# A change to a kernel

A Trainium2 kernel in Tile for eight cores. Each change is traced through the code before it is run; then its result is given, and at the end why.

## The inputs

From the reference program:

~~~python
kernel_name = 'mk_seq_postln_d1_jaxref_r4_a7640d'
_drawn_inputs = setup_float32
def setup_float32(seed: int=0):
    np.random.seed(seed)
    _w = jnp.asarray
    def _L0_attn_setup():
        import jax, jax.numpy as jnp
        import numpy as np
        B, S, D, H = (2, 512, 512, 16)
        HD = D // H
        key = jax.random.key(0)
        kx, kq, kk, kv, ko = jax.random.split(key, 5)
        scale = 1.0 / np.sqrt(D)
        return {'x': jax.random.normal(kx, (B, S, D), dtype=jnp.float32), 'wq': jax.random.normal(kq, (D, D), dtype=jnp.float32) * scale, 'wk': jax.random.normal(kk, (D, D), dtype=jnp.float32) * scale, 'wv': jax.random.normal(kv, (D, D), dtype=jnp.float32) * scale, 'wo': jax.random.normal(ko, (D, D), dtype=jnp.float32) * scale}
    _L0_attn_in = _L0_attn_setup()
    def _L0_ffn_setup():
        import jax, jax.numpy as jnp
        import numpy as np
        RANK = 64
        SCALING = 1.0 / RANK
        TEMPERATURE = 1.0
        key = jax.random.key(0)
        k_x, k_a, k_b, k_w = jax.random.split(key, 4)
        B_, S, D = (4, 512, 512)
        E, R, O = (8, RANK, 512)
        x = jax.random.normal(k_x, (B_, S, D), dtype=jnp.float32)
        A = jax.random.normal(k_a, (E, R, D), dtype=jnp.float32) * (1.0 / np.sqrt(D))
        Bw = jax.random.normal(k_b, (E, O, R), dtype=jnp.float32) * 0.02
        Wr = jax.random.normal(k_w, (E, D), dtype=jnp.float32) * (1.0 / np.sqrt(D))
        br = jnp.zeros((E,), dtype=jnp.float32)
        return {'x': x, 'A': A, 'B': Bw, 'Wr': Wr, 'br': br}
    _L0_ffn_in = _L0_ffn_setup()
    _d = {'L0_attn_x': _L0_attn_in['x'], 'L0_attn_wq': _L0_attn_in['wq'], 'L0_attn_wk': _L0_attn_in['wk'], 'L0_attn_wv': _L0_attn_in['wv'], 'L0_attn_wo': _L0_attn_in['wo'], 'L0_ffn_A': _L0_ffn_in['A'], 'L0_ffn_B': _L0_ffn_in['B'], 'L0_ffn_Wr': _L0_ffn_in['Wr'], 'L0_ffn_br': _L0_ffn_in['br']}
    _x0 = _d['L0_attn_x']
    _d['L0_attn_x'] = jax.random.normal(jax.random.fold_in(jax.random.key(0), 1), (4, 1024, 512), dtype=_x0.dtype)
    del _x0
    return _d
def setup_float32(seed=0):
    import zlib
    import numpy as np
    out = dict(_drawn_inputs(seed))
    spreads = {'L0_ffn_br': (0.0, 0.8)}
    factors = {'L0_ffn_A': 8.0, 'L0_ffn_B': 8.0, 'L0_ffn_Wr': 8.0}
    for name, (base, spread) in spreads.items():
        noise = np.random.default_rng([zlib.crc32(name.encode()), seed]).standard_normal(out[name].shape)
        drawn = base * np.exp(spread * noise) if base else spread * noise
        out[name] = jnp.asarray(drawn.astype(out[name].dtype))
    for name, factor in factors.items():
        out[name] = (out[name] * factor).astype(out[name].dtype)
    return out
def setup_inputs():
    return {k: jnp.asarray(v).astype(jnp.bfloat16) for k, v in setup_float32(0).items()}
~~~

## The kernel

This version passes the check below.

~~~python
import concourse.bass as bass
import concourse.tile as tile
from concourse import mybir
from concourse.masks import make_identity
BF = mybir.dt.bfloat16
F32 = mybir.dt.float32
U32 = mybir.dt.uint32
ACT = mybir.ActivationFunctionType
OP = mybir.AluOpType
AX = mybir.AxisListType
GROUP = [list(range(8))]
NQB = 4
SHIFT = 56.0
def input_shard_spec():
    return {
        "L0_attn_x": (("core_a", "core_b"), None, None),
        "L0_attn_wq": ("hbm", None),
        "L0_attn_wk": ("hbm", None),
        "L0_attn_wv": ("hbm", None),
    }
def kernel(tc, ins, outs):
    from contextlib import ExitStack
    with ExitStack() as ctx:
        Kernel(tc, ins, outs, ctx).run()
class Kernel:
    def __init__(self, tc, ins, outs, ctx):
        self.tc, self.nc, self.ins, self.out = tc, tc.nc, ins, outs[0]
        self.per = ctx.enter_context(tc.sbuf_pool(name="per", bufs=1))
        self.wk = ctx.enter_context(tc.sbuf_pool(name="wk", bufs=2))
        self.pp = ctx.enter_context(tc.sbuf_pool(name="pp", bufs=24))
        self.ps = ctx.enter_context(tc.psum_pool(name="ps", bufs=3))
        self.pm = ctx.enter_context(tc.psum_pool(name="pm", bufs=2))
    def misc(self, shape, dt):
        return self.pm.tile(shape, dt, name="m", tag="m")
    def stile(self, shape, dt):
        return self.ps.tile(shape, dt, name="s", tag="s")
    def load(self):
        nc, per, ins = self.nc, self.per, self.ins
        x = ins["L0_attn_x"]
        self.xs = per.tile([128, 8, 512], BF, name="xs")
        self.wraw = {n: per.tile([128, 2, 512], BF, name="raw" + n) for n in ("wq", "wk", "wv")}
        xv = x[0, :, :].rearrange("(t p) d -> p t d", p=128)
        w = {n: ins["L0_attn_" + n][:, :].rearrange("(t p) d -> p t d", p=128) for n in ("wq", "wk", "wv")}
        nc.sync.dma_start(out=self.xs[:, 0:2, :], in_=xv[:, 0:2, :])
        nc.scalar.dma_start(out=self.wraw["wq"][:], in_=w["wq"])
        nc.sync.dma_start(out=self.xs[:, 2:4, :], in_=xv[:, 2:4, :])
        nc.scalar.dma_start(out=self.wraw["wk"][:], in_=w["wk"])
        nc.sync.dma_start(out=self.xs[:, 4:8, :], in_=xv[:, 4:8, :])
        nc.sync.dma_start(out=self.wraw["wv"][:], in_=w["wv"])
        self.ident = per.tile([128, 128], BF, name="ident")
        make_identity(nc, self.ident[:])
        pid = nc.partition_id()
        self.pid = pid
        self.half = pid % 2
        self.bat = pid // 2
        half = self.half
        self.xo = per.tile([128, 4, 512], BF, name="xo")
        xo_v = x[0, :, :].rearrange("(b h p) d -> h p b d", p=128, h=2)
        nc.sync.dma_start(out=self.xo[:], in_=xo_v[bass.ds(half, 1), :, :, :].rearrange("h p b d -> (h p) b d"))
        self.wos = per.tile([128, 4, 2, 256], BF, name="wos")
        wo_v = ins["L0_attn_wo"][:, :].rearrange("(t p) (h j) -> h p t j", p=128, h=2)
        nc.sync.dma_start(out=self.wos[:, :, 0, :], in_=wo_v[bass.ds(half, 1), :, :, :].rearrange("h p t j -> (h p) t j"))
        nc.sync.dma_start(out=self.wos[:, :, 1, :], in_=wo_v[bass.ds(1 - half, 1), :, :, :].rearrange("h p t j -> (h p) t j"))
        self.as_ = per.tile([128, 4, 512], BF, name="as_")
        nc.sync.dma_start(out=self.as_[:], in_=ins["L0_ffn_A"][:, :, :].rearrange("e r d -> (e r) d").rearrange("(t p) d -> p t d", p=128))
        self.bs = per.tile([128, 4, 8, 64], BF, name="bs")
        for t in range(4):
            nc.sync.dma_start(out=self.bs[:, t, :, :], in_=ins["L0_ffn_B"][:, t * 128 : (t + 1) * 128, :].rearrange("e p r -> p e r"))
        self.wrs = per.tile([8, 512], BF, name="wrs")
        nc.sync.dma_start(out=self.wrs[:], in_=ins["L0_ffn_Wr"][:, :])
        self.br = per.tile([128, 8], BF, name="br")
        brv = ins["L0_ffn_br"]
        nc.sync.dma_start(out=self.br[:], in_=bass.AP(brv, 0, [[0, 128], [1, 8]]) if not hasattr(brv, "partition_broadcast") else brv[:].partition_broadcast(128))
        self.xT = per.tile([128, 4, 1024], BF, name="xT")
        self.wT = {n: per.tile([128, 4, 256], BF, name=n + "T") for n in ("wq", "wk", "wv")}
        self.qT = per.tile([128, 2, 1024], BF, name="qT")
        self.kT = per.tile([128, 2, 1024], BF, name="kT")
        self.vA = per.tile([128, 8, 8, 33], BF, name="vA")
        nc.gpsimd.memset(self.vA[:, :, :, 32:33], 1.0)
        self.woT = per.tile([128, 4, 512], BF, name="woT")
        self.AT = per.tile([128, 4, 512], BF, name="AT")
        self.BT = per.tile([128, 4, 512], BF, name="BT")
        self.WrT = per.tile([128, 4, 8], BF, name="WrT")
        self.iota = per.tile([128, 8], F32, name="iota")
        nc.gpsimd.iota(self.iota[:], pattern=[[1, 8]], base=0, channel_multiplier=0, allow_small_or_imprecise_dtypes=True)
        self.shift = per.tile([128, 1], F32, name="shift")
        nc.gpsimd.memset(self.shift[:], -SHIFT)
        self.mhalf = per.tile([128, 1], F32, name="mhalf")
        nc.gpsimd.memset(self.mhalf[:], -0.5)
        self.ex = [per.tile([128, 8, 256], BF, name=f"ex{i}") for i in range(NQB)]
        self.ga = [per.tile([128, 8, 512], BF, name=f"ga{i}") for i in range(NQB)]
    def copy(self, eng, out, in_):
        if eng == "act":
            self.nc.scalar.copy(out, in_)
        else:
            self.nc.vector.tensor_copy(out, in_)
    def tx(self, tt, pool="m", eng="dve"):
        t = (self.misc if pool == "m" else self.stile)([128, 2, 4, 128], BF)
        for j in range(2):
            for dc in range(4):
                self.nc.tensor.transpose(t[:, j, dc, :], self.xs[:, tt + j, dc * 128 : dc * 128 + 128], self.ident[:])
        self.copy(eng, self.xT[:, :, tt * 128 : tt * 128 + 256].rearrange("p d (t j) -> p t d j", j=128), t[:])
    def tw(self, n, pool="m", eng="dve"):
        t = (self.misc if pool == "m" else self.stile)([128, 2, 4, 128], BF)
        for j in range(2):
            for ic in range(4):
                self.nc.tensor.transpose(t[:, j, ic, :], self.wraw[n][:, j, ic * 128 : ic * 128 + 128], self.ident[:])
        self.copy(eng, self.wT[n][:, :, :].rearrange("p i (t j) -> p t i j", j=128), t[:])
    def proj(self, n, hg, th, pool="m", eng="dve"):
        dst = self.qT if n == "wq" else self.kT
        t = (self.misc if pool == "m" else self.stile)([128, 512], F32)
        for ic in range(4):
            self.nc.tensor.matmul(t[:], lhsT=self.wT[n][:, ic, hg * 128 : hg * 128 + 128], rhs=self.xT[:, ic, th * 512 : th * 512 + 512], start=(ic == 0), stop=(ic == 3))
        self.copy(eng, dst[:, hg, th * 512 : th * 512 + 512], t[:])
    def vproj(self, cp):
        t = self.misc([128, 2, 256], F32)
        for j in range(2):
            c = 2 * cp + j
            for ic in range(4):
                self.nc.tensor.matmul(t[:, j, :], lhsT=self.xT[:, ic, c * 128 : c * 128 + 128], rhs=self.wT["wv"][:, ic, :], start=(ic == 0), stop=(ic == 3))
        self.copy("dve", self.vA[:, 2 * cp : 2 * cp + 2, :, 0:32], t[:].rearrange("p c (h d) -> p c h d", d=32))
    def late_t(self, which, jp):
        t = self.misc([128, 2, 4, 128], BF)
        for j in range(2):
            for ot in range(4):
                col = 2 * jp + j
                if which == "wo":
                    src = self.wos[:, ot, jp, j * 128 : j * 128 + 128]
                elif which == "A":
                    src = self.as_[:, ot, col * 128 : col * 128 + 128]
                else:
                    src = self.bs[:, ot, 2 * col : 2 * col + 2, :]
                self.nc.tensor.transpose(t[:, j, ot, :], src, self.ident[:])
        dst = {"wo": self.woT, "A": self.AT, "B": self.BT}[which]
        o = dst[:, 2 * jp : 2 * jp + 2, :].rearrange("p j (t o) -> p j t o", o=128)
        if which == "B":
            self.nc.vector.tensor_scalar(out=o, in0=t[:], scalar1=1.0 / 64.0, scalar2=None, op0=OP.mult)
        else:
            self.copy("dve", o, t[:])
    def wr_t(self):
        t = self.misc([128, 4, 8], BF)
        for dc in range(4):
            self.nc.tensor.transpose(t[:, dc, :], self.wrs[:, dc * 128 : dc * 128 + 128], self.ident[0:8, 0:8])
        self.copy("dve", self.WrT[:], t[:])
    def scores(self, qb, hg, cp):
        nc = self.nc
        s = [self.stile([128, 2, 2, 256], F32) for _ in range(2)]
        for ci in range(2):
            for h in range(4):
                c = 2 * cp + ci
                nc.tensor.matmul(
                    s[h // 2][:, h % 2, ci, :],
                    lhsT=self.kT[32 * h : 32 * h + 32, hg, c * 128 : c * 128 + 128],
                    rhs=self.qT[32 * h : 32 * h + 32, hg, qb * 256 : qb * 256 + 256],
                    start=True,
                    stop=True,
                )
        return s
    def exps(self, key, s):
        for u in range(2):
            p = self.pp.tile([128, 2, 2, 256], BF, name="p", tag="p")
            self.nc.scalar.activation(p[:], s[u][:], ACT.Exp, bias=self.shift[:])
            self.P[key + (u,)] = p
    def pv(self, qb, hg, half):
        nc = self.nc
        t = self.misc([128, 4, 33], F32)
        for h in range(4):
            for c in range(8):
                p = self.P[(qb, hg, c // 2, h // 2)]
                nc.tensor.matmul(
                    t[:, h, :],
                    lhsT=p[:, h % 2, c % 2, half * 128 : half * 128 + 128],
                    rhs=self.vA[:, c, hg * 4 + h, :],
                    start=(c == 0),
                    stop=(c == 7),
                )
        if hg == 0 and half == 0:
            self.at[qb] = self.wk.tile([128, 2, 8, 32], BF, name="at", tag="at")
        r = self.wk.tile([128, 4, 1], F32, name="r", tag="r")
        nc.vector.reciprocal(r[:], t[:, :, 32:33])
        nc.vector.tensor_tensor(
            out=self.at[qb][:, half, hg * 4 : hg * 4 + 4, :],
            in0=t[:, :, 0:32],
            in1=r[:].to_broadcast([128, 4, 32]),
            op=OP.mult,
        )
        if hg == 1 and half == 1:
            self.exchange(qb)
    def exchange(self, qb):
        nc, tc = self.nc, self.tc
        at = self.at[qb][:].rearrange("p t h d -> p t (h d)")
        own = self.wk.tile([128, 256], BF, name="own", tag="own")
        snd = self.wk.tile([128, 256], BF, name="snd", tag="snd")
        nc.vector.tensor_copy(snd[:], at[:, bass.ds(1 - self.half, 1), :].rearrange("p t d -> p (t d)"))
        nc.vector.tensor_copy(own[:], at[:, bass.ds(self.half, 1), :].rearrange("p t d -> p (t d)"))
        ex = self.ex[qb]
        with tc.collective(replica_groups=GROUP, shared_outs=[ex[:]], sems=1) as cc:
            inc = cc.remote_dma_broadcast_einops(ex[:], snd[:], remote_sem=cc.sems[0], repeat="R p f -> S p R f")
            cc.wait_inc(cc.sems[0], 16 if inc is None else inc, acquire=[ex[:]])
        self.own[qb] = own
    def post0(self, qb):
        nc = self.nc
        rcv = self.wk.tile([128, 256], BF, name="rcv", tag="rcv")
        exv = self.ex[qb][:].rearrange("p (a h) f -> p a h f", h=2)
        nc.vector.tensor_copy(rcv[:], exv[:, bass.ds(self.bat, 1), bass.ds(1 - self.half, 1), :].rearrange("p a t d -> p (a t d)"))
        t = self.misc([128, 4, 128], BF)
        for j in range(4):
            src = self.own[qb] if j < 2 else rcv
            nc.tensor.transpose(t[:, j, :], src[:, (j % 2) * 128 : (j % 2) * 128 + 128], self.ident[:])
        aT = self.wk.tile([128, 4, 128], BF, name="aT", tag="aT")
        self.copy("dve", aT[:], t[:])
        self.aT = aT
    def norm(self, y, out):
        nc = self.nc
        st = self.wk.tile([128, 6], F32, name="st", tag="st")
        mv = self.wk.tile([128, 2], F32, name="mv", tag="mv")
        rs = self.wk.tile([128, 2], F32, name="rs", tag="rs")
        nc.vector.bn_stats(st[:], y[:])
        nc.vector.bn_aggr(mv[:], st[:])
        nc.gpsimd.tensor_scalar(out=rs[:, 0:1], in0=mv[:, 1:2], scalar1=1e-5, scalar2=None, op0=OP.add)
        nc.gpsimd.tensor_tensor(out=rs[:, 1:2], in0=rs[:, 0:1], in1=self.mhalf[:], op=OP.pow)
        nc.vector.tensor_scalar(out=out, in0=y[:], scalar1=mv[:, 0:1], scalar2=rs[:, 1:2], op0=OP.subtract, op1=OP.mult)
    def post1(self, qb):
        nc = self.nc
        t = self.misc([128, 512], F32)
        for j in range(4):
            nc.tensor.matmul(t[:], lhsT=self.aT[:, j, :], rhs=self.woT[:, j, :], start=(j == 0), stop=(j == 3))
        y = self.wk.tile([128, 512], F32, name="y", tag="y")
        nc.vector.tensor_tensor(out=y[:], in0=t[:], in1=self.xo[:, qb, :], op=OP.add)
        self.x1 = self.wk.tile([128, 512], BF, name="x1", tag="x1")
        self.norm(y, self.x1[:])
    def post2(self, qb):
        nc = self.nc
        t = self.misc([128, 4, 128], BF)
        for j in range(4):
            nc.tensor.transpose(t[:, j, :], self.x1[:, j * 128 : j * 128 + 128], self.ident[:])
        self.x1T = self.wk.tile([128, 4, 128], BF, name="x1T", tag="x1T")
        self.copy("dve", self.x1T[:], t[:])
    def post3(self, qb):
        nc, wk = self.nc, self.wk
        lg = self.misc([128, 8], F32)
        for j in range(4):
            nc.tensor.matmul(lg[:], lhsT=self.x1T[:, j, :], rhs=self.WrT[:, j, :], start=(j == 0), stop=(j == 3))
        hp = self.misc([128, 512], F32)
        for j in range(4):
            nc.tensor.matmul(hp[:], lhsT=self.x1T[:, j, :], rhs=self.AT[:, j, :], start=(j == 0), stop=(j == 3))
        l = wk.tile([128, 8], F32, name="l", tag="l")
        mx = wk.tile([128, 8], F32, name="mx", tag="mx")
        ix = wk.tile([128, 8], U32, name="ix", tag="ix")
        ixf = wk.tile([128, 1], F32, name="ixf", tag="ixf")
        nm = wk.tile([128, 1], F32, name="nm", tag="nm")
        e = wk.tile([128, 8], F32, name="e", tag="e")
        se = wk.tile([128, 2], F32, name="se", tag="se")
        oh = wk.tile([128, 8, 1], F32, name="oh", tag="oh")
        nc.vector.tensor_tensor(out=l[:], in0=lg[:], in1=self.br[:], op=OP.add)
        nc.vector.max(mx[:], l[:])
        nc.vector.tensor_scalar(out=nm[:], in0=mx[:, 0:1], scalar1=-1.0, scalar2=None, op0=OP.mult)
        nc.scalar.activation(e[:], l[:], ACT.Exp, bias=nm[:], accum_out=se[:, 0:1])
        nc.vector.max_index(ix[:], mx[:], l[:])
        nc.vector.tensor_copy(ixf[:], ix[:, 0:1])
        nc.vector.reciprocal(se[:, 1:2], se[:, 0:1])
        nc.vector.tensor_scalar(out=oh[:, :, 0], in0=self.iota[:], scalar1=ixf[:], scalar2=se[:, 1:2], op0=OP.is_equal, op1=OP.mult)
        hm = wk.tile([128, 8, 64], BF, name="hm", tag="hm")
        nc.vector.tensor_tensor(out=hm[:], in0=hp[:].rearrange("p (e r) -> p e r", e=8), in1=oh[:].to_broadcast([128, 8, 64]), op=OP.mult)
        self.hm = hm
    def post4(self, qb):
        nc = self.nc
        hm = self.hm[:].rearrange("p e r -> p (e r)")
        t = self.misc([128, 4, 128], BF)
        for j in range(4):
            nc.tensor.transpose(t[:, j, :], hm[:, j * 128 : j * 128 + 128], self.ident[:])
        self.hT = self.wk.tile([128, 4, 128], BF, name="hT", tag="hT")
        self.copy("dve", self.hT[:], t[:])
    def post5(self, qb):
        nc, tc = self.nc, self.tc
        t = self.misc([128, 512], F32)
        for j in range(4):
            nc.tensor.matmul(t[:], lhsT=self.hT[:, j, :], rhs=self.BT[:, j, :], start=(j == 0), stop=(j == 3))
        y = self.wk.tile([128, 512], F32, name="y2", tag="y2")
        nc.vector.tensor_tensor(out=y[:], in0=t[:], in1=self.x1[:], op=OP.add)
        o = self.wk.tile([128, 512], BF, name="o", tag="o")
        self.norm(y, o[:])
        ga = self.ga[qb]
        with tc.collective(replica_groups=GROUP, shared_outs=[ga[:]], sems=1) as cc:
            inc = cc.remote_dma_broadcast_einops(ga[:], o[:], remote_sem=cc.sems[0], repeat="R p f -> S p R f")
            cc.wait_inc(cc.sems[0], 16 if inc is None else inc, acquire=[ga[:]])
        ov = self.out[:, :, :].rearrange("a (t h p) d -> t p a h d", p=128, h=2)
        for a in range(4):
            nc.sync.dma_start(out=ov[qb, :, a], in_=ga[:, 2 * a : 2 * a + 2, :])
    def run(self):
        tc = self.tc
        self.P, self.at, self.own = {}, {}, {}
        self.load()
        E = mybir.EngineType
        quads = [(qb, hg, cp) for qb in range(NQB) for hg in range(2) for cp in range(4)]
        timed = {}
        def at(k, cost, fn, *a):
            timed.setdefault(k, []).append((cost, lambda: fn(*a)))
        bg = []
        def add(cost, fn, *a, **kw):
            bg.append((cost, lambda: fn(*a, **kw)))
        add(1.06, self.proj, "wk", 0, 1)
        add(0.55, self.tw, "wv")
        add(1.06, self.proj, "wk", 1, 0)
        add(1.06, self.proj, "wq", 1, 0)
        add(1.06, self.proj, "wk", 1, 1)
        for cp in range(4):
            add(1.06, self.vproj, cp)
        for w in ("wo", "A", "B"):
            for jp in range(2):
                add(0.55, self.late_t, w, jp)
        add(0.3, self.wr_t)
        add(1.06, self.proj, "wq", 0, 1)
        add(1.06, self.proj, "wq", 1, 1)
        LAG = {0: 3, 1: 1, 2: 1, 3: 1}
        for qb in range(NQB):
            for hg in range(2):
                k0 = qb * 8 + hg * 4 + 4
                if qb == 0 and hg == 0:
                    k0 += 2
                for h in range(2):
                    at(k0 + h, 0.86, self.pv, qb, hg, h)
            for i, f in enumerate((self.post0, self.post1, self.post2, self.post3, self.post4, self.post5)):
                at(qb * 8 + 12 + i, 0.3 if i in (0, 2, 4) else 1.06, f, qb)
        with tc.manual_schedule(engines={E.PE, E.Activation}):
            self.tx(0, "s", "dve")
            self.tw("wq", "m", "act")
            self.tw("wk", "m", "act")
            self.tx(2, "s", "dve")
            self.proj("wk", 0, 0, "s", "dve")
            self.proj("wq", 0, 0, "m", "act")
            s = self.scores(*quads[0])
            self.tx(4, "m", "dve")
            self.tx(6, "m", "dve")
            for k, q in enumerate(quads):
                self.exps(q, s)
                if k + 1 < len(quads):
                    s = self.scores(*quads[k + 1])
                budget = 1.3
                for cost, fn in timed.pop(k, []):
                    fn()
                    budget -= cost
                while bg and budget > 0.2:
                    cost, fn = bg.pop(0)
                    fn()
                    budget -= cost
            for k in sorted(timed):
                for _, fn in timed[k]:
                    fn()
~~~

## The check

Each version is built for the chip and then run in the instruction-level simulator with its race detector on. The run must end, and the outputs must be finite and agree with the reference within bounds. A version can fail by a data race, a semaphore race, a deadlock, NaN or inf, wrong values, a read of memory that it has not written, or a refusal by the build. The simulator fills memory that was never written with NaN and refuses most reads of bytes that still belong to an earlier tile. Tile gives a tile its slot at its first write; tiles of one tag take their slots in the order in which the code first writes them, while other ready work may be reordered; a deadlock over slots is found when the kernel is built.

## Change 1, to the kernel above

~~~diff
--- before.py
+++ after.py
@@ -42,11 +42,16 @@
         xv = x[0, :, :].rearrange("(t p) d -> p t d", p=128)
         w = {n: ins["L0_attn_" + n][:, :].rearrange("(t p) d -> p t d", p=128) for n in ("wq", "wk", "wv")}
         nc.sync.dma_start(out=self.xs[:, 0:2, :], in_=xv[:, 0:2, :])
-        nc.scalar.dma_start(out=self.wraw["wq"][:], in_=w["wq"])
+        nc.scalar.dma_start(out=self.wraw["wk"][:, 0, :], in_=w["wk"][:, 0, :])
+        nc.scalar.dma_start(out=self.wraw["wq"][:, 0, :], in_=w["wq"][:, 0, :])
         nc.sync.dma_start(out=self.xs[:, 2:4, :], in_=xv[:, 2:4, :])
-        nc.scalar.dma_start(out=self.wraw["wk"][:], in_=w["wk"])
-        nc.sync.dma_start(out=self.xs[:, 4:8, :], in_=xv[:, 4:8, :])
+        nc.sync.dma_start(out=self.xs[:, 4:6, :], in_=xv[:, 4:6, :])
+        nc.sync.dma_start(out=self.xs[:, 6:8, :], in_=xv[:, 6:8, :])
+        nc.scalar.dma_start(out=self.wraw["wk"][:, 1, :], in_=w["wk"][:, 1, :])
+        nc.scalar.dma_start(out=self.wraw["wq"][:, 1, :], in_=w["wq"][:, 1, :])
         nc.sync.dma_start(out=self.wraw["wv"][:], in_=w["wv"])
+        self.zero = per.tile([128, 512], BF, name="zero")
+        nc.vector.memset(self.zero[:], 0.0)
         self.ident = per.tile([128, 128], BF, name="ident")
         make_identity(nc, self.ident[:])
         pid = nc.partition_id()
@@ -83,8 +88,6 @@
         self.WrT = per.tile([128, 4, 8], BF, name="WrT")
         self.iota = per.tile([128, 8], F32, name="iota")
         nc.gpsimd.iota(self.iota[:], pattern=[[1, 8]], base=0, channel_multiplier=0, allow_small_or_imprecise_dtypes=True)
-        self.shift = per.tile([128, 1], F32, name="shift")
-        nc.gpsimd.memset(self.shift[:], -SHIFT)
         self.mhalf = per.tile([128, 1], F32, name="mhalf")
         nc.gpsimd.memset(self.mhalf[:], -0.5)
         self.ex = [per.tile([128, 8, 256], BF, name=f"ex{i}") for i in range(NQB)]
@@ -94,24 +97,32 @@
             self.nc.scalar.copy(out, in_)
         else:
             self.nc.vector.tensor_copy(out, in_)
-    def tx(self, tt, pool="m", eng="dve"):
+    def tx(self, tt, pool="m", engs=("dve", "dve")):
         t = (self.misc if pool == "m" else self.stile)([128, 2, 4, 128], BF)
         for j in range(2):
             for dc in range(4):
                 self.nc.tensor.transpose(t[:, j, dc, :], self.xs[:, tt + j, dc * 128 : dc * 128 + 128], self.ident[:])
-        self.copy(eng, self.xT[:, :, tt * 128 : tt * 128 + 256].rearrange("p d (t j) -> p t d j", j=128), t[:])
-    def tw(self, n, pool="m", eng="dve"):
-        t = (self.misc if pool == "m" else self.stile)([128, 2, 4, 128], BF)
-        for j in range(2):
-            for ic in range(4):
-                self.nc.tensor.transpose(t[:, j, ic, :], self.wraw[n][:, j, ic * 128 : ic * 128 + 128], self.ident[:])
-        self.copy(eng, self.wT[n][:, :, :].rearrange("p i (t j) -> p t i j", j=128), t[:])
-    def proj(self, n, hg, th, pool="m", eng="dve"):
+        o = self.xT[:, :, tt * 128 : tt * 128 + 256].rearrange("p d (t j) -> p t d j", j=128)
+        if engs[0] == engs[1]:
+            self.copy(engs[0], o, t[:])
+        else:
+            for j in range(2):
+                self.copy(engs[j], o[:, j], t[:, j])
+    def tw(self, n, j, pool="m", eng="dve"):
+        t = (self.misc if pool == "m" else self.stile)([128, 4, 128], BF)
+        for ic in range(4):
+            self.nc.tensor.transpose(t[:, ic, :], self.wraw[n][:, j, ic * 128 : ic * 128 + 128], self.ident[:])
+        self.copy(eng, self.wT[n][:, :, j * 128 : j * 128 + 128], t[:])
+    def proj(self, n, hg, t0, nt, pool="m", eng="dve"):
         dst = self.qT if n == "wq" else self.kT
-        t = (self.misc if pool == "m" else self.stile)([128, 512], F32)
+        t = (self.misc if pool == "m" else self.stile)([128, nt], F32)
         for ic in range(4):
-            self.nc.tensor.matmul(t[:], lhsT=self.wT[n][:, ic, hg * 128 : hg * 128 + 128], rhs=self.xT[:, ic, th * 512 : th * 512 + 512], start=(ic == 0), stop=(ic == 3))
-        self.copy(eng, dst[:, hg, th * 512 : th * 512 + 512], t[:])
+            self.nc.tensor.matmul(t[:], lhsT=self.wT[n][:, ic, hg * 128 : hg * 128 + 128], rhs=self.xT[:, ic, t0 : t0 + nt], start=(ic == 0), stop=(ic == 3))
+        self.copy(eng, dst[:, hg, t0 : t0 + nt], t[:])
+    def warm(self, n):
+        t = self.stile([128, 512], F32)
+        for _ in range(n):
+            self.nc.tensor.matmul(t[:], lhsT=self.zero[:, 0:128], rhs=self.zero[:], start=True, stop=True)
     def vproj(self, cp):
         t = self.misc([128, 2, 256], F32)
         for j in range(2):
@@ -159,45 +170,47 @@
     def exps(self, key, s):
         for u in range(2):
             p = self.pp.tile([128, 2, 2, 256], BF, name="p", tag="p")
-            self.nc.scalar.activation(p[:], s[u][:], ACT.Exp, bias=self.shift[:])
+            self.nc.scalar.activation(p[:], s[u][:], ACT.Exp, bias=-SHIFT)
             self.P[key + (u,)] = p
-    def pv(self, qb, hg, half):
-        nc = self.nc
-        t = self.misc([128, 4, 33], F32)
-        for h in range(4):
-            for c in range(8):
-                p = self.P[(qb, hg, c // 2, h // 2)]
-                nc.tensor.matmul(
-                    t[:, h, :],
-                    lhsT=p[:, h % 2, c % 2, half * 128 : half * 128 + 128],
-                    rhs=self.vA[:, c, hg * 4 + h, :],
-                    start=(c == 0),
-                    stop=(c == 7),
-                )
-        if hg == 0 and half == 0:
-            self.at[qb] = self.wk.tile([128, 2, 8, 32], BF, name="at", tag="at")
-        r = self.wk.tile([128, 4, 1], F32, name="r", tag="r")
-        nc.vector.reciprocal(r[:], t[:, :, 32:33])
-        nc.vector.tensor_tensor(
-            out=self.at[qb][:, half, hg * 4 : hg * 4 + 4, :],
-            in0=t[:, :, 0:32],
-            in1=r[:].to_broadcast([128, 4, 32]),
-            op=OP.mult,
-        )
-        if hg == 1 and half == 1:
+    def pv(self, qb, hg, cs=range(8)):
+        nc = self.nc
+        if 0 in cs:
+            self.pvt = (self.stile if qb == NQB - 1 else self.misc)([128, 2, 4, 33], F32)
+        t = self.pvt
+        for half in range(2):
+            for h in range(4):
+                for c in cs:
+                    p = self.P[(qb, hg, c // 2, h // 2)]
+                    nc.tensor.matmul(
+                        t[:, half, h, :],
+                        lhsT=p[:, h % 2, c % 2, half * 128 : half * 128 + 128],
+                        rhs=self.vA[:, c, hg * 4 + h, :],
+                        start=(c == 0),
+                        stop=(c == 7),
+                    )
+        if 7 not in cs:
+            return
+        if hg == 0:
+            self.snd[qb] = self.wk.tile([128, 8, 32], BF, name="snd", tag="snd")
+            self.own[qb] = self.wk.tile([128, 8, 32], BF, name="own", tag="own")
+        r = self.wk.tile([128, 2, 4, 1], F32, name="r", tag="r")
+        nc.vector.reciprocal(r[:], t[:, :, :, 32:33])
+        for dst, half in ((self.snd[qb], 1 - self.half), (self.own[qb], self.half)):
+            nc.vector.tensor_tensor(
+                out=dst[:, hg * 4 : hg * 4 + 4, :],
+                in0=t[:, bass.ds(half, 1), :, 0:32].rearrange("p a h d -> p (a h) d"),
+                in1=r[:, bass.ds(half, 1), :, :].rearrange("p a h d -> p (a h) d").to_broadcast([128, 4, 32]),
+                op=OP.mult,
+            )
+        if hg == 1:
             self.exchange(qb)
     def exchange(self, qb):
         nc, tc = self.nc, self.tc
-        at = self.at[qb][:].rearrange("p t h d -> p t (h d)")
-        own = self.wk.tile([128, 256], BF, name="own", tag="own")
-        snd = self.wk.tile([128, 256], BF, name="snd", tag="snd")
-        nc.vector.tensor_copy(snd[:], at[:, bass.ds(1 - self.half, 1), :].rearrange("p t d -> p (t d)"))
-        nc.vector.tensor_copy(own[:], at[:, bass.ds(self.half, 1), :].rearrange("p t d -> p (t d)"))
         ex = self.ex[qb]
+        snd = self.snd[qb][:].rearrange("p h d -> p (h d)")
         with tc.collective(replica_groups=GROUP, shared_outs=[ex[:]], sems=1) as cc:
-            inc = cc.remote_dma_broadcast_einops(ex[:], snd[:], remote_sem=cc.sems[0], repeat="R p f -> S p R f")
+            inc = cc.remote_dma_broadcast_einops(ex[:], snd, remote_sem=cc.sems[0], repeat="R p f -> S p R f")
             cc.wait_inc(cc.sems[0], 16 if inc is None else inc, acquire=[ex[:]])
-        self.own[qb] = own
     def post0(self, qb):
         nc = self.nc
         rcv = self.wk.tile([128, 256], BF, name="rcv", tag="rcv")
@@ -205,7 +218,7 @@
         nc.vector.tensor_copy(rcv[:], exv[:, bass.ds(self.bat, 1), bass.ds(1 - self.half, 1), :].rearrange("p a t d -> p (a t d)"))
         t = self.misc([128, 4, 128], BF)
         for j in range(4):
-            src = self.own[qb] if j < 2 else rcv
+            src = self.own[qb][:].rearrange("p h d -> p (h d)") if j < 2 else rcv[:]
             nc.tensor.transpose(t[:, j, :], src[:, (j % 2) * 128 : (j % 2) * 128 + 128], self.ident[:])
         aT = self.wk.tile([128, 4, 128], BF, name="aT", tag="aT")
         self.copy("dve", aT[:], t[:])
@@ -255,6 +268,15 @@
         nc.vector.tensor_tensor(out=l[:], in0=lg[:], in1=self.br[:], op=OP.add)
         nc.vector.max(mx[:], l[:])
         nc.vector.tensor_scalar(out=nm[:], in0=mx[:, 0:1], scalar1=-1.0, scalar2=None, op0=OP.mult)
+        self.router = (lambda: self.post3b(hp, l, mx, ix, ixf, nm, e, se, oh))
+        if qb == NQB - 1:
+            self.flush_router()
+    def flush_router(self):
+        f, self.router = self.router, None
+        if f:
+            f()
+    def post3b(self, hp, l, mx, ix, ixf, nm, e, se, oh):
+        nc, wk = self.nc, self.wk
         nc.scalar.activation(e[:], l[:], ACT.Exp, bias=nm[:], accum_out=se[:, 0:1])
         nc.vector.max_index(ix[:], mx[:], l[:])
         nc.vector.tensor_copy(ixf[:], ix[:, 0:1])
@@ -289,61 +311,79 @@
             nc.sync.dma_start(out=ov[qb, :, a], in_=ga[:, 2 * a : 2 * a + 2, :])
     def run(self):
         tc = self.tc
-        self.P, self.at, self.own = {}, {}, {}
+        self.P, self.snd, self.own, self.router = {}, {}, {}, None
         self.load()
         E = mybir.EngineType
         quads = [(qb, hg, cp) for qb in range(NQB) for hg in range(2) for cp in range(4)]
-        timed = {}
-        def at(k, cost, fn, *a):
-            timed.setdefault(k, []).append((cost, lambda: fn(*a)))
-        bg = []
-        def add(cost, fn, *a, **kw):
-            bg.append((cost, lambda: fn(*a, **kw)))
-        add(1.06, self.proj, "wk", 0, 1)
-        add(0.55, self.tw, "wv")
-        add(1.06, self.proj, "wk", 1, 0)
-        add(1.06, self.proj, "wq", 1, 0)
-        add(1.06, self.proj, "wk", 1, 1)
+        tasks = []
+        def add(e, d, cost, fn, *a, **kw):
+            tasks.append((e, d, cost, lambda: fn(*a, **kw)))
+        add(0, 1, 0.55, self.tx, 4)
+        add(0, 1, 0.43, self.proj, "wk", 0, 512, 256)
+        add(1, 2, 0.55, self.tx, 6)
+        add(1, 2, 0.43, self.proj, "wk", 0, 768, 256)
+        add(1, 3, 0.27, self.tw, "wk", 1)
+        add(1, 3, 0.27, self.tw, "wq", 1)
+        add(2, 3, 0.43, self.proj, "wq", 1, 0, 256)
+        add(2, 3, 0.86, self.proj, "wk", 1, 0, 512)
+        add(3, 5, 0.86, self.proj, "wk", 1, 512, 512)
+        add(4, 9, 0.27, self.tw, "wv", 0)
+        add(4, 9, 0.27, self.tw, "wv", 1)
+        add(4, 7, 0.86, self.proj, "wq", 0, 256, 512)
         for cp in range(4):
-            add(1.06, self.vproj, cp)
-        for w in ("wo", "A", "B"):
+            add(4, 10, 0.86, self.vproj, cp)
+        add(4, 11, 1.73, self.pv, 0, 0)
+        add(4, 11, 0.86, self.proj, "wq", 1, 256, 512)
+        add(8, 15, 1.73, self.pv, 0, 1)
+        for w in ("wo", "A"):
             for jp in range(2):
-                add(0.55, self.late_t, w, jp)
-        add(0.3, self.wr_t)
-        add(1.06, self.proj, "wq", 0, 1)
-        add(1.06, self.proj, "wq", 1, 1)
-        LAG = {0: 3, 1: 1, 2: 1, 3: 1}
-        for qb in range(NQB):
-            for hg in range(2):
-                k0 = qb * 8 + hg * 4 + 4
-                if qb == 0 and hg == 0:
-                    k0 += 2
-                for h in range(2):
-                    at(k0 + h, 0.86, self.pv, qb, hg, h)
-            for i, f in enumerate((self.post0, self.post1, self.post2, self.post3, self.post4, self.post5)):
-                at(qb * 8 + 12 + i, 0.3 if i in (0, 2, 4) else 1.06, f, qb)
+                add(4, 19, 0.55, self.late_t, w, jp)
+        add(4, 19, 0.2, self.wr_t)
+        add(12, 19, 1.73, self.pv, 1, 0)
+        for jp in range(2):
+            add(4, 19, 0.55, self.late_t, "B", jp)
+        add(4, 23, 0.43, self.proj, "wq", 0, 768, 256)
+        add(4, 27, 0.43, self.proj, "wq", 1, 768, 256)
+        for qb in range(NQB - 1):
+            e = 15 if qb == 0 else 12 + 8 * qb
+            if qb:
+                add(qb * 8 + 8, qb * 8 + 11, 1.73, self.pv, qb, 1)
+            add(e, 99, 0.27, self.post0, qb)
+            add(e, 99, 0.86, self.post1, qb)
+            add(e + 2, 99, 0.27, self.post2, qb)
+            add(e + 2, 99, 0.96, self.post3, qb)
+            if qb:
+                add(qb * 8 + 12, qb * 8 + 15, 1.73, self.pv, qb + 1, 0)
+            add(e + 4, 99, 0.27, self.post4, qb)
+            add(e + 4, 99, 0.86, self.post5, qb)
         with tc.manual_schedule(engines={E.PE, E.Activation}):
-            self.tx(0, "s", "dve")
-            self.tw("wq", "m", "act")
-            self.tw("wk", "m", "act")
-            self.tx(2, "s", "dve")
-            self.proj("wk", 0, 0, "s", "dve")
-            self.proj("wq", 0, 0, "m", "act")
+            self.warm(8)
+            self.tx(0, "s", ("dve", "act"))
+            self.tw("wk", 0, "m", "dve")
+            self.tw("wq", 0, "m", "act")
+            self.proj("wk", 0, 0, 256, "s", "dve")
+            self.proj("wq", 0, 0, 256, "m", "act")
+            self.tx(2, "s", ("dve", "dve"))
             s = self.scores(*quads[0])
-            self.tx(4, "m", "dve")
-            self.tx(6, "m", "dve")
+            self.proj("wk", 0, 256, 256, "m", "dve")
+            carry = 0.0
             for k, q in enumerate(quads):
+                self.flush_router()
                 self.exps(q, s)
-                if k + 1 < len(quads):
+                budget = 1.3 + min(carry, 0.0)
+                for t in [t for t in tasks if t[1] <= k]:
+                    tasks.remove(t)
+                    t[3]()
+                    budget -= t[2]
+                last = k + 1 == len(quads)
+                if not last:
                     s = self.scores(*quads[k + 1])
-                budget = 1.3
-                for cost, fn in timed.pop(k, []):
-                    fn()
-                    budget -= cost
-                while bg and budget > 0.2:
-                    cost, fn = bg.pop(0)
-                    fn()
-                    budget -= cost
-            for k in sorted(timed):
-                for _, fn in timed[k]:
-                    fn()
+                while tasks and (last or (tasks[0][0] <= k and tasks[0][2] < budget + 0.5)):
+                    t = tasks.pop(0)
+                    t[3]()
+                    budget -= t[2]
+                carry = budget
+            qb = NQB - 1
+            self.pv(qb, 1)
+            for f in (self.post0, self.post1, self.post2, self.post3, self.post4, self.post5):
+                f(qb)
~~~

### Trace

1. Hunks in order.
   - load: `wraw["wk"]` and `wraw["wq"]` arrive in halves, `xs` in four slices, and there is a new `zero` [128,512] bf16.
   - load: the `shift` tile is gone.
   - `tx` may copy its halves on two engines. `tw` is per half. `proj` takes `t0, nt`. `warm` is new and uses tag "s".
   - `exps` takes `bias=-SHIFT`.
   - `pv` handles both halves in one tile [128,2,4,33] and writes `snd`/`own` directly; tag "at" is gone.
   - `exchange` and `post0` use the new shapes.
   - `post3` defers its tail to `post3b` through `self.router`.
   - `run` has a new task list with earliest trip e, deadline d and cost.

2. DMAs. `w["wk"][:, 0, :]` fills `wraw["wk"][:, 0, :]`, and half 1 follows. The x slices 0:2, 2:4, 4:6 and 6:8 cover all 8. No byte is left out. The memset of `zero` is traced before `warm(8)` reads it. The growth is 1 KiB per partition, while `at`'s 1 KiB per slot disappears.

3. `warm`: [128,512] F32 is exactly one bank, with lhsT 128x128 and rhs 128x512. All eight matmuls use start=True and write one bank from one row tile, so they stay in program order. Nothing reads the tile, so its slot is released after the last matmul.

4. `tx(0, "s", ("dve","act"))`: t is 2048 bytes, one bank. Could DVE and ACT collide there? Tile orders any same-bank pair of two engines within a tensor, so the copies serialise. `o[:, j]` is [128,4,128] and matches `t[:, j]`. `tw` writes `wT[:, :, j*128:+128]` from [128,4,128], the same placement as the old rearrange.

5. Slots of "s" (3 of 2 banks, A, B, C): warm A, tx0 B, proj wk C, tx2 A, scores(0) B and C, scores(1) A and B. Each earlier reader is a copy or exp traced before the next user. "m" has 2 banks, so the total is 6+2=8. Before the loop it runs tw wk, tw wq, proj wq, proj wk, each closed by its copy.

6. Projection coverage.
   - kT hg0: 0-255, 256-511, 512-767, 768-1023. kT hg1: 0-511, 512-1023.
   - qT each hg: 0-255, 256-767, 768-1023.
   - `scores(quads[k+1])` is traced after tasks with d <= k. scores(2) needs kT from 512 (d=1), scores(3) from 768 (d=2), scores(4) hg1 (d=3), scores(6) (d=5).
   - scores(8) needs qT 256 (d=7), scores(12) (d=11), scores(24) (d=23), scores(28) (d=27).

   All are written first.

7. `pv` PSUM: 264 F32 = 1056 bytes, one bank. `start` clears the bits of the whole bank. Is another group open then? Every call uses `cs=range(8)`, and c is the innermost loop, so each (half,h) group ends before the next starts. Finished data is kept, since only bits are cleared.

8. `pv` reads: `t[:, ds(half,1), :, 0:32]` has strides 132 and 33, so (a h) merges. `r` has strides 4 and 1. Each input is [128,4,32], only one of them in PSUM. The destinations swap halves exactly as the old `snd` and `own` copies did. `post0` flattens h d to 256, as before.

9. Does the deferred router survive? `post4` reads `self.hm`, set only by `post3b`, which is flushed at the next trip's start. If post3 and post4 of one block ran in one trip, hm would be missing or stale. The budget has to be run by hand (end-of-trip budget in brackets).
   - k0 tx4, wk (.32); k1 tx6, wk, two tw (-.22); k2 wq1, wk1 (-.21); k3 wk1-512 (.23).
   - k4 both wv, wq0 (-.10); k5 vproj0 (.34); k6 vproj1,2 (-.42); k7 vproj3 (.02).
   - k8 pv(0,0) (-.43); k9 wq1-256 (.01); k10 pv(0,1) (-.43); k11 wo x2 (-.23).
   - k12 A x2, wr (-.23); k13 none, since 1.73 is not below 1.57; k14 pv(1,0) (-.43); k15 B x2 (-.23).
   - k16 two wq, post0(0) (-.06); k17 post1, post2 (.11); k18 post3(0) (.34).
   - k19 flush, forced pv(1,1) (-.43), and post4 is refused (.27 against .07); k20 post4, post5 (-.26).
   - k21 post0(1), post1(1) (-.09); k22 post2, post3(1) (-.02); k23 flush, forced pv(2,0) (-.45); k24 post4, post5 (-.28).
   - k25 none; k26 pv(2,1) (-.43); k27 none; k28 post0(2), post1(2) (.17); k29 none; k30 post2, post3(2) (.07).
   - k31 flush, forced pv(3,0), then post4(2), post5(2).

   Every post4 follows its flush. Block 3 calls `flush_router()` inside post3.

10. Held PSUM: `hp` keeps one "m" slot from post3 to post3b. post3 is the last "m" user in trips 18, 22 and 30, and the flush precedes the forced pv. Hence PE never asks for a slot whose release is traced later. ACT's router exp waits only for DVE work on matmuls already issued.

11. The "p" ring: 24 slots are 12 quads. exps(12) needs pv(0,0), run at k8; exps(16) pv(0,1), k10; exps(20) pv(1,0), k14; exps(24) pv(1,1), k19; exps(28) pv(2,0), k23. All come earlier. Each pv also follows the exps of its quads: pv(1,1) at 19 reads quads 12-15, pv(3,0) at 31 reads 24-27.

12. "own" has 2 slots. own[2] is first written at k23, and own[0] is last read by post0(0) at k16. own[3] is at k31, own[1] read at k21. x1(1) is made at k21, after post5(0). Block 3's `pvt` takes an "s" slot, freed by exps already traced.

13. vA is complete at k7, before pv(0,0). woT, AT, WrT and BT are done by k15, before post1(0). `tasks.remove(t)` compares distinct lambdas, so it removes the intended entry.

14. `bias=-SHIFT`: the old tile held -56 in each partition, so the value is the same. The Trainium skill says scale and bias may be immediates, at less cost than a pointer. How the builder lowers a float bias is not printed, so no fault can be drawn from it.

15. Collectives: every core traces the same sequence ex0, ex1, ga0, ex2, ga1 and so on, each with its own semaphore and destination. `snd[2]` reuses the slot of `snd[0]`, whose send Tile tracks.

16. Weighing: no fault was found. The riskiest new access is `post4` reading `self.hm`. It is closed by `self.flush_router()` at each trip's start, with post3 falling in trips 18, 22 and 30 and post4 in 20, 24 and 31. The remaining doubt is the builder's handling of the float bias and the dynamic broadcast operand. The version is expected to pass.

Verdict before the run: it passes the check (chance of passing: 77 in 100).

### Result

The version passed the check.

## Why change 1 passed

A near version read memory that it had not written, or went out of bounds:

~~~text
concourse.bass_interp.WorkerFailure: Worker process crashed during simulation: 1 (exit code 1), 2 (exit code 1), 3 (exit code 1), 4 (exit code 1), 5 (exit code 1), 6 (exit code 1), 7 (exit code 1), 8 (exit code 1)
Worker 1 raised RuntimeError: Attempt to read data for sbuf tensor kT_157 (id: 23) accessed memory that's uninitialized
(The other workers' errors are in this exception's `raised`, and on stderr.)
~~~

From that version to this one:

~~~diff
--- before.py
+++ after.py
@@ -317,45 +317,44 @@
         quads = [(qb, hg, cp) for qb in range(NQB) for hg in range(2) for cp in range(4)]
         tasks = []
-        def add(e, cost, fn, *a, **kw):
-            tasks.append([e, cost, lambda: fn(*a, **kw)])
-        add(0, 0.55, self.tx, 4)
-        add(0, 0.43, self.proj, "wk", 0, 512, 256)
-        add(1, 0.55, self.tx, 6)
-        add(1, 0.43, self.proj, "wk", 0, 768, 256)
-        add(2, 0.27, self.tw, "wk", 1)
-        add(2, 0.27, self.tw, "wq", 1)
-        add(2, 0.43, self.proj, "wq", 1, 0, 256)
-        add(2, 0.86, self.proj, "wk", 1, 0, 512)
-        add(3, 0.86, self.proj, "wk", 1, 512, 512)
-        add(4, 0.27, self.tw, "wv", 0)
-        add(4, 0.27, self.tw, "wv", 1)
-        add(4, 0.86, self.proj, "wq", 0, 256, 512)
+        def add(e, d, cost, fn, *a, **kw):
+            tasks.append((e, d, cost, lambda: fn(*a, **kw)))
+        add(0, 1, 0.55, self.tx, 4)
+        add(0, 1, 0.43, self.proj, "wk", 0, 512, 256)
+        add(1, 2, 0.55, self.tx, 6)
+        add(1, 2, 0.43, self.proj, "wk", 0, 768, 256)
+        add(1, 3, 0.27, self.tw, "wk", 1)
+        add(1, 3, 0.27, self.tw, "wq", 1)
+        add(2, 3, 0.43, self.proj, "wq", 1, 0, 256)
+        add(2, 3, 0.86, self.proj, "wk", 1, 0, 512)
+        add(3, 5, 0.86, self.proj, "wk", 1, 512, 512)
+        add(4, 9, 0.27, self.tw, "wv", 0)
+        add(4, 9, 0.27, self.tw, "wv", 1)
+        add(4, 7, 0.86, self.proj, "wq", 0, 256, 512)
         for cp in range(4):
-            add(4, 0.86, self.vproj, cp)
-        add(4, 1.73, self.pv, 0, 0)
-        add(4, 0.86, self.proj, "wq", 1, 256, 512)
-        add(8, 1.73, self.pv, 0, 1)
+            add(4, 10, 0.86, self.vproj, cp)
+        add(4, 11, 1.73, self.pv, 0, 0)
+        add(4, 11, 0.86, self.proj, "wq", 1, 256, 512)
+        add(8, 15, 1.73, self.pv, 0, 1)
         for w in ("wo", "A"):
             for jp in range(2):
-                add(4, 0.55, self.late_t, w, jp)
-        add(4, 0.2, self.wr_t)
+                add(4, 19, 0.55, self.late_t, w, jp)
+        add(4, 19, 0.2, self.wr_t)
+        add(12, 19, 1.73, self.pv, 1, 0)
         for jp in range(2):
-            add(4, 0.55, self.late_t, "B", jp)
-        add(4, 0.43, self.proj, "wq", 0, 768, 256)
-        add(4, 0.43, self.proj, "wq", 1, 768, 256)
-        add(12, 1.73, self.pv, 1, 0)
+            add(4, 19, 0.55, self.late_t, "B", jp)
+        add(4, 23, 0.43, self.proj, "wq", 0, 768, 256)
+        add(4, 27, 0.43, self.proj, "wq", 1, 768, 256)
         for qb in range(NQB - 1):
-            e = 14 + 8 * qb - (2 if qb else 0)
-            add(e, 0.27, self.post0, qb)
-            add(e, 0.86, self.post1, qb)
-            add(e + 2, 0.27, self.post2, qb)
-            add(e + 2, 0.96, self.post3, qb)
-            add(e + 4, 0.27, self.post4, qb)
-            add(e + 4, 0.86, self.post5, qb)
-            if qb < 2:
-                add(qb * 8 + 16, 1.73, self.pv, qb + 1, 1)
-                add(qb * 8 + 20, 1.73, self.pv, qb + 2, 0)
-            tasks[-1] = tasks[-1]
-        tasks = [t for _, t in sorted(enumerate(tasks), key=lambda z: (max(z[1][0], 4) if z[1][0] > 4 else 0, z[0]))]
+            e = 15 if qb == 0 else 12 + 8 * qb
+            if qb:
+                add(qb * 8 + 8, qb * 8 + 11, 1.73, self.pv, qb, 1)
+            add(e, 99, 0.27, self.post0, qb)
+            add(e, 99, 0.86, self.post1, qb)
+            add(e + 2, 99, 0.27, self.post2, qb)
+            add(e + 2, 99, 0.96, self.post3, qb)
+            if qb:
+                add(qb * 8 + 12, qb * 8 + 15, 1.73, self.pv, qb + 1, 0)
+            add(e + 4, 99, 0.27, self.post4, qb)
+            add(e + 4, 99, 0.86, self.post5, qb)
         with tc.manual_schedule(engines={E.PE, E.Activation}):
             self.warm(8)
@@ -372,14 +371,16 @@
                 self.flush_router()
                 self.exps(q, s)
-                if k + 1 < len(quads):
+                budget = 1.3 + min(carry, 0.0)
+                for t in [t for t in tasks if t[1] <= k]:
+                    tasks.remove(t)
+                    t[3]()
+                    budget -= t[2]
+                last = k + 1 == len(quads)
+                if not last:
                     s = self.scores(*quads[k + 1])
-                budget = 1.3 + min(carry, 0.0)
-                last = k + 1 == len(quads)
-                while tasks and (budget > 0.25 or last) and (tasks[0][0] <= k or last):
-                    if len(tasks) > 0 and tasks[0][1] > budget + 0.5 and not last:
-                        break
-                    _, cost, fn = tasks.pop(0)
-                    fn()
-                    budget -= cost
+                while tasks and (last or (tasks[0][0] <= k and tasks[0][2] < budget + 0.5)):
+                    t = tasks.pop(0)
+                    t[3]()
+                    budget -= t[2]
                 carry = budget
             qb = NQB - 1
~~~

`scores` for quad k+1 is traced in trip k and reads slices of `kT` and `qT` that background `proj` tasks write. Trace order is all that puts the write first.

The near version had only an earliest trip and a budget, and its tasks ran after `scores`. Its trip 2 goes:
- 1.3 - 0.27 - 0.27 - 0.43 leaves 0.33.
- `proj "wk", 1, 0, 512` costs 0.86, above 0.33 + 0.5, so the loop breaks.
- Trip 3 then traces `scores` for quad (0, 1, 0), which reads `kT[:, 1, 0:256]` before any write.

The message names `kT` and uninitialized memory. Trip 3 is the likely read, since it is the first such one by hand count.

Here each task has a last trip d, and `for t in [t for t in tasks if t[1] <= k]` runs overdue tasks before `scores(*quads[k + 1])`. With the `tw` tasks moved to trip 1, trip 2 starts at 1.08. It runs both projections and ends at -0.21, so at trip 3 the deadline has nothing to force. In this schedule only `pv` calls are forced, in trips 19, 23 and 31. For `kT` the deadline is the guarantee.

The rule, write traced before read, follows from the code; the message shows the result of breaking it.

On a chip. No chip run of this version is shown, and a pass in the simulator leaves that open.

The trace in hindsight. The forecast was right. Step 6 decided it: it matched every `kT` and `qT` slice that a background `proj` task writes with the `scores` trip and deadline that need it, and step 9's budgets recount correctly. Step 16 ranked `post4` reading `self.hm` as the riskiest access; the near version broke at `kT`, which step 6 had closed.

Step 15 is false in "ex0, ex1, ga0, ex2, ga1": by step 9's own trips `post5(1)` runs in trip 24 and `pv(2,1)` in trip 26, so ga1 precedes ex2. Every core still traces one order.

The pass settles step 14's doubt on the float `bias=-SHIFT`, and step 16's on the dynamic broadcast operand, for build and simulator only. Both had rested on unprinted builder behaviour.

To carry over. When producer tasks are placed by a cost budget between consumers traced at fixed trips, run the budget by hand for each trip and check that every slice is written before the trip that reads it. Look for a deadline that forces it ahead of the read.
